# A change to a kernel

A Trainium2 kernel in raw Bass. Each change is traced through the code before it is run; then its result is given, and at the end why.

## The inputs

From the reference program:

~~~python
kernel_name = 'mk_gnn_preln_d2_gnn_r8_d529f2'
~~~

The reference program's inputs, by name, type and shape:

~~~text
x: float32 [6250, 512]
src: int32 [100000]
dst: int32 [100000]
L0_gnn_W: float32 [8, 512, 64]
L0_gnn_att_w: float32 [8, 128]
L1_gnn_norm1_g: float32 [512]
L1_gnn_norm1_b: float32 [512]
L1_gnn_norm2_g: float32 [512]
L1_gnn_norm2_b: float32 [512]
L1_gnn_W_conv: float32 [512, 512]
L1_gnn_b_conv: float32 [512]
L1_gnn_Wq: float32 [512, 512]
L1_gnn_Wk: float32 [512, 512]
L1_gnn_Wv: float32 [512, 512]
L1_gnn_Wo: float32 [512, 512]
L1_gnn_proj: float32 [256, 64]
~~~

## The kernel

This version passes the check below. Parts that the changes do not touch are left out, as marked.

~~~python
from contextlib import ExitStack
import concourse.bass as bass
from concourse import mybir
P = 128
F32 = mybir.dt.float32
BF16 = mybir.dt.bfloat16
I32 = mybir.dt.int32
I16 = mybir.dt.int16
ALU = mybir.AluOpType
ACT = mybir.ActivationFunctionType
AX_X = mybir.AxisListType.X
N = 6250
E = 100000
D = 512
KD = D // P
H, O = 8, 64
TILES = (N + P - 1) // P
LAST = N - (TILES - 1) * P
HO = O + 1
ACC_W = H * HO
# ... lines 21 to 25 left out
COLS = 1024
# ... lines 27 to 38 left out
PAD_SPAN = COLS // 4
assert N <= PAD_MINOR and 2 * (P - 1) + PAD_SPAN <= min(N, 1 << 10) and PAD_COLS <= PAD_SPAN
AD_W = 14 * D
assert EDGE_ROWS * EDGE_COLS == E and 2 * PAD_COLS >= LOT - 1 and 2 * TILES <= P and P * COLS == 1 << ALL_BITS
SB = COLS // P
LOTS = SB // 2
# ... lines 45 to 48 left out
CH = 2 * SB
# ... lines 50 to 55 left out
M = 256
# ... lines 57 to 61 left out
        self.sem, self.names, self.n = sem, list(names), 0
        self.at = {name: i + 1 for i, name in enumerate(self.names)}
        assert len(self.at) == len(self.names)
    def done(self, instruction, name):
        assert self.names[self.n] == name, (self.names[self.n], name)
        self.n += 1
        instruction.then_inc(self.sem, 1)
    def wait(self, engine, name):
        engine.wait_ge(self.sem, self.at[name])
def build(nc, x, src, dst, W0, att_w, norm1_g, norm1_b, norm2_g, norm2_b, W_conv, b_conv, Wq, Wk, Wv, Wo, proj, out):
    with ExitStack() as ctx:
# ... lines 73 to 76 left out
        def sem(name):
            return ctx.enter_context(nc.semaphore(name))
        v, s, g, pet = nc.vector, nc.scalar, nc.gpsimd, nc.tensor
# ... lines 80 to 83 left out
        x1_table = nc.dram_tensor("x1_table", (TILES * P, D), F32).ap()
        h1_table = nc.dram_tensor("h1_table", (TILES * P, D), F32).ap()
        acc = sb("acc", [P, TILES, ACC_W], F32)
        big = sb("big", [P, BIG_W], F32)
        minorA = sb("minorA", [P, SB, P], I16)
        minorB = sb("minorB", [P, SB, P], I16)
        nodeB = sb("nodeB", [P, SB, P], BF16)
        tables = sb("tables", [P, 2, LOTS, P], I32)
        tileA = tables[0:1, 0, :, :].rearrange("p a r -> p (a r)").rearrange("p (r a) -> p r a", a=LOTS)
        onehot = sb("onehot", [P, 2, SB, P], F32)
        onehotT0 = sb("onehotT0", [P, COLS], BF16)
# ... lines 95 to 98 left out
        def load_tiles(engine, table, row, first=0):
# ... lines 100 to 108 left out
        pad_keys = sb("pad_keys", [P, PAD_SPAN], I32)
        ones = sb("ones", [P, H], F32)
# ... lines 111 to 122 left out
        stat = sb("stat", [P, 4, TILES], F32)
# ... lines 124 to 130 left out
        small = sb("small", [P, 96], F32)
# ... lines 132 to 134 left out
        rows2_flat = part_of(SB * D, SB // 2 * D)
        ad_flat = part_of(SB * D + SB // 2 * D, AD_W)
        keys_flat = part_of(SB * D + SB // 2 * D + AD_W, 2 * COLS)
        wk_flat = part_of(SB * D + SB // 2 * D + AD_W + 2 * COLS, 2 * COLS)
        rows = rows_flat.rearrange("p (a b) -> p a b", b=D)
# ... lines 140 to 174 left out
        psA = pb("psA", [P, COLS], F32)
        psB = pb("psB", [P, COLS], F32)
        psCD = pb("psCD", [P, 3 * 512], F32)
        psC, psD = psCD[:, 0:COLS], psCD[:, COLS:3 * 512]
# ... lines 179 to 210 left out
        for flat, at in spaces.values():
# ... lines 212 to 218 left out
        dve_link = sem("dve_link")
# ... lines 220 to 244 left out
        hold = sem("hold")
        look_ready = sem("look_ready")
        done = sem("done")
        DENSE_PAIRS = TILES // 2
        CROSSINGS = 2 * (ALL_BITS - ROW_BITS)
        class Sort:
            def __init__(self, name, bufs, ps, copied, own_stages):
                self.bufs, self.ps, self.copied = bufs, ps, copied
                self.step, self.turned = sem("sort_step" + name), sem("turned" + name)
# ... lines 254 to 309 left out
        head_cols = acc_flat.rearrange("p (t h w) -> p t h w", t=TILES, w=HO)
# ... lines 311 to 324 left out
        x_in = [sem(f"x_in{q}") for q in range(4)]
        x_last = sem("x_last")
        zeroed = sem("zeroed")
        normed = sem("normed")
        moments = sem("moments")
        x1_ready = sem("x1_ready")
        x1_stored = sem("x1_stored")
        var1_ready = sem("var1_ready")
        rstd1_ready = sem("rstd1_ready")
        h1_ready = sem("h1_ready")
        h1_stored = [sem(f"h1_stored{q}") for q in range(4)]
        den_ready = sem("den_ready")
# ... lines 337 to 353 stand in the diff
        mean1, var1, dif1 = (keyX[:, 512 + 64 * n:512 + 64 * n + TILES] for n in range(3))
        def load_nodes(sp, r, q):
            sp.dma_start(nodes_all[:, q, :], slot_nodes[r, :].broadcast_to([P, COLS])).then_inc(row_loaded[q], 16)
        def load_masks(sp, b):
            sp.dma_start(breaks[:, b.k, 0:P], mask_table[bass.ds(b(P, 0), P), :]).then_inc(masks_in[b.k], 16)
            sp.dma_start(chunk_marks[0:H, b.k, :, :], chunk_table[:, bass.ds(b(CH, 0), CH)].unsqueeze(0)
                         .broadcast_to([H, 2, CH])).then_inc(masks_in[b.k], 16)
        def layer0_sync(sp):
            sp.wait_ge(slots_stored, 16 * (1 + H + 2))
            sp.wait_ge(look_ready, 1)
            for q in range(2):
                load_nodes(sp, slice(q, q + 1), q)
            for n in range(2):
                load_masks(sp, batch(n))
            def next_nodes(b, q):
                sp.wait_ge(onehotT_ready, b(2, q + 1))
                load_nodes(sp, bass.ds(b(2, q + 2), 1), q)
# ... lines 371 to 377 left out
            with sp.Fori(0, BATCHES // 2 - 1) as i:
# ... lines 379 to 386 left out
                sp.wait_ge(masks_in[k], 32 * ((BATCHES + 1 - k) // 2))
            sp.wait_ge(lot_added, ADD_CREDIT + ROWS * LOTS)
            for q in range(4):
# ... lines 390 to 414 stand in the diff
                for q in range(2):
                    pool.wait_ge(idx2, b(2, q + 1))
                    if under_sort and q == 1:
                        pool.wait_ge(sortB_done, 1)
                    for a in range(LOTS):
                        pool.wait_ge(lot_ps, b(LB, q * LOTS + a + 1))
                        pool.sem_inc(hold, 1)
                        for u in (2 * a, 2 * a + 1):
                            g.indirect_dma_start(ring[:, b.k, q * SB + u, :], None, feat_table,
                                                 bass.IndirectOffsetOnAxis(ap=idx[:, 2 * b.k + q, u:u + 1], axis=0)).then_inc(rows_arrived[b.k], 16)
# ... lines 425 to 427 left out
            with pool.Fori(1, BATCHES // 2) as i:
# ... lines 429 to 432 left out
            def scale_sums(t):
                row = head_cols[:, bass.ds(t, 1), :, 0:O].rearrange("p a h o -> p (a h) o")
                g.tensor_tensor(row, row, maxd[:, bass.ds(t, 1), :].rearrange("p a h -> p (a h)").unsqueeze(2)
                                .broadcast_to([P, H, O]), ALU.mult).then_inc(x_scaled, 1)
# ... lines 437 to 439 left out
        def layer0_scalar(act, link, links):
            def put_indices(minor_t, r, q, signal):
                s.copy(idx[:, q, :], minor_t[:, :, bass.ds(r, 1)].rearrange("p b a -> p (b a)")).then_inc(signal, 1)
# ... lines 443 to 447 left out
            def keep_onehot(b, q):
                act.wait_ge(turned_ps, b(2, q + 1))
                s.copy(onehot[:, q, :, :].rearrange("p b n -> p (b n)"), onehot_ps).then_inc(onehot_ready, 1)
# ... lines 451 to 465 left out
            def feed(b, this=None):
# ... lines 467 to 470 left out
                act.sem_inc(hold, 1)
                wait_count(act, weights_turned, b(1, 0))
                s.copy(dst_logit.rearrange("p (c h) -> p c h", h=H), ring[:, b.k, :, ACC_W:ROW_W]).then_inc(dst_kept, 1)
                act.wait_ge(logit_done, b(1, 1))
                s.copy(logit, logit_ps).then_inc(logit_kept, 1)
                keep_onehot(b, 0)
                for q in range(2):
                    put_indices(minorA, b(2, 4 + q), 2 * b.k + q, idx2)
# ... lines 479 to 487 left out
            for r in range(4):
                put_indices(minorA, r, r, idx2)
            keep_parts(batch(0))
            feed(batch(0))
            with act.Fori(0, BATCHES // 2) as i:
                for c in range(2):
# ... lines 494 to 547 stand in the diff
                dve.wait_ge(row_loaded[q], b(16, 16))
                wait_count(dve, turned_ps, b(2, q - 1))
                v.tensor_scalar(onehotT[q], nodes_all[:, q, :], iota_col[:, 0:1], None,
# ... lines 551 to 567 left out
            def carry_runs(b):
                continues, passes = chunk_marks[0:H, b.k, 0, :], chunk_marks[0:H, b.k, 1, :]
                now, last = running[0:H, b.k, :], running[0:H, 1 - b.k, CH:CH + 1]
                v.tensor_copy(now[:, 0:1], last).then_inc(carry_step, 1)
# ... lines 572 to 583 left out
            def find_tops(b):
# ... lines 585 to 596 left out
                v.tensor_tensor(drop[0:H, :], carry[0:H, 0:1], top[0:H, 0:1], ALU.subtract).then_inc(top_step, 1)
                after(6)
                v.tensor_tensor(top, logit, top, ALU.subtract).then_inc(top_step, 1)
            def make_factors(b):
                dve.wait_ge(factor_done, b(1, 1))
                v.scalar_tensor_tensor(factors[0:H, :], ident[0:H, 0:H], factor[0:H, 0:1], ident[0:H, 0:H],
                                       ALU.mult, ALU.subtract).then_inc(factors_ready, 1)
            def rescale(b, tile):
                dve.wait_ge(lot_added, b(LB, ADD_CREDIT))
                row = head_cols[:, bass.ds(tile, 1), :, :].rearrange("p a h w -> p (a h) w")
# ... lines 607 to 654 left out
            dve.sem_inc(lot_added, ADD_CREDIT)
# ... lines 656 to 659 left out
            with dve.Fori(0, BATCHES // 2) as i:
                for c in range(2):
                    pass_batch(Batch(i, c), Batch(i, c + 1))
            pass_batch(batch(BATCHES - 1), None)
            dve.wait_ge(lot_added, ADD_CREDIT + ROWS * LOTS)
# ... lines 665 to 739 stand in the diff
                pe.wait_ge(onehotT_ready, b(2, q + 1))
                if q == 0:
                    wait_count(pe, parts_kept, b(1, 0))
                    wait_count(pe, logit_kept, b(1, 0))
                for u in range(SB):
                    ins = pet.matmul(look_ps_of[:, q, u, :, :].rearrange("p n h -> p (n h)"),
                                     onehotT[q][:, u * P:(u + 1) * P],
                                     look[:, bass.ds(tiles[u // 2], 1), :, :].rearrange("p a n h -> p (a n h)"),
# ... lines 748 to 820 left out
            with pe.Fori(0, BATCHES // 2) as i:
# ... lines 822 to 827 left out
        Wc_s = blocks(ad_flat[:, 0:KD * D])
        Wq_s = blocks(ad_flat[:, 4 * D:8 * D])
        Wk_s = blocks(ad_flat[:, 8 * D:12 * D])
# ... lines 831 to 837 stand in the diff
        def scratch(width):
            at[0] += width
            assert at[0] <= TILES * ACC_W
            return acc_flat[:, at[0] - width:at[0]]
        attnT = scratch(KD * MAXN).rearrange("p (k n) -> p k n", k=KD)
        hT = rows2_flat[:, 2 * D:2 * D + KD * MAXN].rearrange("p (k n) -> p k n", k=KD)
        qT = nodes_all[:, :, :].rearrange("p q c -> p (q c)").bitcast(F32).rearrange("p (j n) -> p j n", j=KD)
# ... lines 845 to 847 left out
        uk = scratch(H * NT * M).rearrange("p (h t m) -> p h t m", h=H, t=NT)
# ... lines 849 to 873 left out
        SPE = Steps(sem("att_pe"), ["hT", "projT", "qT", "kT", "v0", "v1", "diag"] + [f"uk{h}" for h in hs] +
                    ["kmT", "kmB", "uq0", "uq1", "kv0"] +
                    [n for h in hs for n in [f"qfT{h}"] + ([f"uq{h + 2}"] if h < H - 2 else []) +
                     ([f"kv{h + 1}"] if h < H - 1 else []) + [f"at{h}"]] + ["aT", "wo", "last"])
        SACT = Steps(sem("att_act"), ["hT", "projT", "qT", "kT", "sq"] + [f"uk{h}" for h in hs] + [f"ek{h}" for h in hs] +
                     ["eq0", "eq1"] + [n for h in hs for n in [f"qfT{h}"] + ([f"eq{h + 2}"] if h < H - 2 else [])] +
                     ["aT", "wo"])
        SDVE = Steps(sem("att_dve"), ["ones", "v0", "v1", "diag", "sel", "ones_mat"] + [f"mk{h}" for h in range(4)] +
                     ["sums"] + [f"mk{h}" for h in range(4, H)] +
# ... lines 883 to 886 left out
                      [f"zd{h}", f"zr{h}", f"at{h}"]] + ["hat0", "hat1"])
        colsum = stat[:, 1, 0:8]
        vecs = alphas[:, :, :].rearrange("p t c -> p (t c)")
# ... lines 890 to 896 stand in the diff
        SHIFT_ROW = 9
        bn1_shift = sem("bn1_shift")
        bn1_ps = sem("bn1_ps")
        acc_cleared = sem("acc_cleared")
        rows_l1 = row_bufs((rows_flat, 4), (ad_flat[:, 6 * D:], 4), (rows2_flat, 2), (wk_flat, 2))
# ... lines 902 to 915 left out
        def lot1_sums(r, b):
            return (psA[:, 0:D], psA[:, D:2 * D], psB[:, 0:D], psB[:, D:2 * D], psD, psE[:, :])[(r.c * SB + b) % SUMS1]
# ... lines 918 to 975 left out
        x1_in = [sem(f"x1_in{n}") for n in range(AHEAD - 8)] + row_loaded + masks_in + x_in
# ... lines 977 to 982 left out
        scale_ps2, shift_ps2 = psB[:, 0:D], psB[:, D:2 * D]
        scale2, shift2, mean2, var2, sd2, g2c, b2c = (vecs[:, 28 + KD * n:28 + KD * (n + 1)] for n in range(7))
        spread2 = [ad_flat[:, (6 + n) * D:(7 + n) * D] for n in range(2)]
# ... lines 986 to 991 left out
        def wait_h1_stored(engine):
            for q in range(4):
                engine.wait_ge(h1_stored[q], 16 * (QUADS + (q == 0)))
        def load_attention(sp):
            for w, place in ((Wq, Wq_s), (Wk, Wk_s), (Wv, Wv_s)):
                sp.dma_start(place, w_by_block(w)).then_inc(Wqkv_loaded, 16)
            for u in range(2):
                sp.dma_start(proj_s[:, :, u, :], proj.rearrange("(t p) d -> p t d", p=P)).then_inc(proj_loaded, 16)
# ... lines 1000 to 1009 stand in the diff
            SPE.wait(sp, "wo")
            for vector, place in ((norm2_g, g2c), (norm2_b, b2c)):
                sp.dma_start(place, vector.rearrange("(k p) -> p k", p=P), allow_slow_non_contiguous=True).then_inc(g2_loaded, 16)
            sp.wait_ge(lot1_added, ADD1_CREDIT + ROWS1 * SB)
            for q in range(2):
                sp.dma_start(h_in[:, q, :], h1_table[q * P:(q + 1) * P, :]).then_inc(hc_in[q], 16)
            def load_x1(t):
                sp.dma_start(x1_places[t % AHEAD], x1_table[t * P:(t + 1) * P, :]).then_inc(x1_in[t % AHEAD], 16)
            for t in range(AHEAD):
                load_x1(t)
            with sp.Fori(0, DENSE_PAIRS - 1) as i:
                for q in range(2):
                    sp.wait_ge(y_ready, i * 2 + (q + 1))
                    sp.dma_start(h_in[:, q, :], h1_table[bass.ds(i * (2 * P) + (2 + q) * P, P), :]).then_inc(hc_in[q], 16)
            sp.wait_ge(y_ready, TILES - 2)
            sp.dma_start(h_in[:, 0, :], h1_table[(TILES - 1) * P:TILES * P, :]).then_inc(hc_in[0], 16)
# ... lines 1026 to 1034 left out
            for q in range(4):
                sp.wait_ge(out_stored[q], 16 * (QUADS + (q == 0)))
        def layer1_gpsimd(pool):
            pool.wait_ge(h1_ready, SCRATCH // ACC_W)
            pool.wait_ge(hA_ready, NT)
# ... lines 1040 to 1052 stand in the diff
                    for b in range(4 * hf, 4 * hf + 4):
                        g.indirect_dma_start(rows_l1[LOTS * r.place + b // 2][:, b % 2 * D:(b % 2 + 1) * D], None, h1_table,
                                             bass.IndirectOffsetOnAxis(ap=idx[:, r.place, b:b + 1], axis=0)).then_inc(h_arrived[r.place][hf], 16)
            for c in range(CYCLE):
                gather_row(Row(None, c))
            with pool.Fori(1, ROWS1 // CYCLE) as i:
# ... lines 1059 to 1066 left out
            def add_y(t, q, n=P):
                y = acc[0:n, bass.ds(t, 1), 0:D].rearrange("p a d -> p (a d)")
                g.tensor_tensor(ysum[0:n, :], ysum[0:n, :], y, ALU.add).then_inc(y_summed, 1)
                g.tensor_tensor(ysum2[0:n, :], ysum2[0:n, :], ysq[0:n, q, :], ALU.add).then_inc(y_summed, 1)
            with pool.Fori(0, DENSE_PAIRS) as i:
                for q in range(2):
                    pool.wait_ge(y_kept, i * 2 + (q + 1))
                    pool.sem_inc(hold, 1)
                    add_y(i * 2 + q, q)
                    pool.wait_ge(y_summed, i * 4 + (2 * q + 2))
                    pool.sem_inc(hold, 1)
# ... lines 1078 to 1086 left out
        def layer1_scalar(act, link, links, put_indices):
# ... lines 1088 to 1090 left out
            act.wait_ge(x1_stored, 16 * TILES)
            for h in hs:
                if h == 5:
                    act.wait_ge(bn1_step, 4)
                    s.activation(sd_c, var_c, ACT.Sqrt, bias=small[:, 0:1]).then_inc(bn1_sd, 1)
                SPE.wait(act, f"uk{h}")
                done(s.copy(uk[:, h, :, :].rearrange("p t m -> p (t m)"), (psA, psB)[h // 2 % 2][:, h % 2 * 512:h % 2 * 512 + 512]), f"uk{h}")
            SDVE.wait(act, "bk")
            SACT.wait(act, f"uk{H - 1}")
# ... lines 1100 to 1103 left out
            def exp_q(h):
                SDVE.wait(act, f"bq{h}")
                if h >= 2:
                    SPE.wait(act, f"qfT{h - 2}")
# ... lines 1108 to 1113 left out
            for h in hs:
                SPE.wait(act, f"qfT{h}")
                if h >= 2:
                    SPE.wait(act, f"at{h - 2}")
# ... lines 1118 to 1120 left out
            SPE.wait(act, "aT")
            done(s.copy(attnT.rearrange("p k n -> p (k n)"), psA[:, :]), "aT")
            SPE.wait(act, "wo")
            done(s.copy(hattn.rearrange("p t d -> p (t d)"), psB[:, :]), "wo")
            def next_indices(r):
                for u in range(2):
                    act.wait_ge(h_arrived[r.place][u], r.turn(64, 64))
                act.sem_inc(hold, 1)
                put_indices(minorB, r(1, RING1), r.place, idx3)
                act.wait_ge(counted1, r(1, 1))
                s.copy(counts[:, bass.ds(r(SB, 0), SB)], counts_ps).then_inc(counts_kept, 1)
            act.sem_inc(counts_kept, 1)
            each_row(act, 0, next_indices)
            act.wait_ge(deg_step, DEG_AT["countsT_ps"])
            s.copy(countsT[:, 0:(BLOCKS1 - 1) * P], countsT_ps[:, 0:(BLOCKS1 - 1) * P]).then_inc(deg_step, 1)
# ... lines 1136 to 1138 left out
            def turn_out(t, q, first=False):
# ... lines 1140 to 1142 left out
                s.copy(aggT[:, q, :], psC[:, q * 512:(q + 1) * 512]).then_inc(aggT_ready, 1)
            def keep_y(t, q, first=False):
                act.wait_ge(y_ready, t + 1)
                act.sem_inc(hold, 1)
                if not first:
                    act.wait_ge(y_summed, t * 2 - 2)
                s.activation(ysq[:, q, :], acc[:, bass.ds(t, 1), 0:D].rearrange("p a d -> p (a d)"),
                             ACT.Square).then_inc(y_kept, 1)
# ... lines 1151 to 1161 left out
            s.activation(sd2, var2, ACT.Sqrt, bias=small[:, 0:1]).then_inc(bn2_sd, 1)
        def layer1_vector(dve, link, links):
            done = SDVE.done
            dve.wait_ge(x1_stored, 16 * TILES)
            done(v.memset(values, 1.0), "ones")
            SDVE.wait(dve, "ones")
            for t, ps in enumerate((psD, psE)):
                SPE.wait(dve, f"v{t}")
                done(v.tensor_copy(values[:, t, :, 0:DH], ps[:, :].rearrange("p (h d) -> p h d", h=H)), f"v{t}")
            SPE.wait(dve, "diag")
# ... lines 1172 to 1176 left out
            def max_k(h):
                SACT.wait(dve, f"uk{h}")
                done(v.tensor_reduce(mxk[:, h:h + 1], uk[:, h, :, :].rearrange("p t m -> p (t m)"), AX_X, ALU.max), f"mk{h}")
            k = [0]
            def step(ins, wait=True):
# ... lines 1182 to 1187 left out
            dve.wait_ge(colsum_ps, 1)
            done(v.tensor_copy(colsum, psC[:, 0:8]), "sums")
            dve.wait_ge(vec_loaded, 32)
            SDVE.wait(dve, "sums")
# ... lines 1192 to 1201 left out
            v.tensor_copy(shift_wide, shift_c.unsqueeze(2).broadcast_to([P, KD, P])).then_inc(bn1_shift, 1)
            for h in range(5, H):
                max_k(h)
            SPE.wait(dve, "kmT")
# ... lines 1206 to 1208 left out
            SPE.wait(dve, "kmB")
# ... lines 1210 to 1212 left out
            def max_q(h):
                SPE.wait(dve, f"uq{h}")
# ... lines 1215 to 1219 left out
            def shift_k(h):
                SACT.wait(dve, f"ek{h}")
                done(v.tensor_scalar(uk[:, h, :, :], uk[:, h, :, :], M ** -0.5, KEPS, ALU.mult, ALU.add), f"kf{h}")
            def keep_kv(h):
                SPE.wait(dve, f"kv{h}")
                if h >= 2:
                    SPE.wait(dve, f"at{h - 2}")
# ... lines 1227 to 1232 left out
            def shift_q(h):
                SACT.wait(dve, f"eq{h}")
# ... lines 1235 to 1239 left out
            for h in hs:
# ... lines 1241 to 1247 left out
                SPE.wait(dve, f"at{h}")
# ... lines 1249 to 1257 left out
            dve.sem_inc(lot1_added, ADD1_CREDIT - 1)
# ... lines 1259 to 1266 left out
            SPE.wait(dve, "aT")
# ... lines 1268 to 1274 left out
            SPE.wait(dve, "wo")
            step(v.memset(acc_flat[:, SCRATCH:SCRATCH + KD * MAXN], 0.0))
            SPE.wait(dve, "last")
            step(v.memset(acc_flat[:, SELECT_AT:], 0.0))
            SACT.wait(dve, "wo")
# ... lines 1280 to 1282 left out
            dve.sem_inc(lot1_added, 1)
# ... lines 1284 to 1301 left out
            def average(t, q, first=False):
                if not first:
                    dve.wait_ge(aggT_ps, t - 1)
                v.tensor_scalar(aggn[:, q, :], acc[:, bass.ds(t, 1), 0:D].rearrange("p a d -> p (a d)"),
                                rdeg[:, bass.ds(t, 1)], None, ALU.mult).then_inc(aggn_ready, 1)
# ... lines 1307 to 1320 left out
            for t in range(NT):
                average(t + 2, t)
                link(make_y(t, t, 16, True))
                v.tensor_tensor(acc[:, t, 0:D], acc[:, t, 0:D], hattn[:, t, :], ALU.add).then_inc(y_ready, 1)
# ... lines 1325 to 1353 left out
            step2(v.tensor_tensor(shift2, b2c, shift2, ALU.subtract))
            on_diagonals(shift2, 1)
            dve.wait_ge(spread2_ps, 2)
            def finish(t, q, first=False):
                if not first:
                    dve.wait_ge(out_ready, t - 3)
                v.tensor_tensor(tbuf[:, q, :], acc[:, bass.ds(t, 1), 0:D].rearrange("p a d -> p (a d)"), scale_ps2,
# ... lines 1361 to 1365 left out
            with dve.Fori(1, QUADS) as i:
                for q in range(4):
                    finish(i * 4 + q, q)
            finish(TILES - 1, 0)
# ... lines 1370 to 1375 stand in the diff
                    ins = pet.transpose(psC[:, k * MAXN + t * P:k * MAXN + (t + 1) * P], hA[:, t, k * P:(k + 1) * P], ident)
            done(ins, "hT")
            pe.wait_ge(proj_loaded, 32)
# ... lines 1379 to 1384 stand in the diff
                if name == "kT":
                    SACT.wait(pe, "qT")
                for j in range(KD):
# ... lines 1388 to 1399 stand in the diff
                    for t in range(NT):
                        c = 512 + n * 16 + 4 * j + t
                        at = j * MAXN + t * P
# ... lines 1403 to 1409 stand in the diff
                j, o = h // 2, DH * (h % 2)
                for t in range(NT):
                    ins = pet.matmul(half_bank(h)[:, t * M:(t + 1) * M], tT[o:o + DH, j, t * P:(t + 1) * P],
                                     projT[o:o + DH, :], start=True, stop=True)
                done(ins, f"{name}{h}")
# ... lines 1415 to 1423 stand in the diff
            pe.wait_ge(bn1_shift, 1)
            pe.wait_ge(Wc_loaded, 16)
            SDVE.wait(pe, "v1")
            for k in range(KD):
                ins = pet.matmul(psE[:, :], shift_wide[:, k, :], Wc_s[:, k, :], start=(k == 0), stop=(k == KD - 1))
            ins.then_inc(bn1_ps, 1)
            SDVE.wait(pe, f"mk{H - 1}")
            done(pet.transpose(psC[0:H, 0:P], mxk, ident), "kmT")
            SDVE.wait(pe, "kmd")
            done(pet.matmul(psC[:, 512:512 + H], ones_mat[0:H, :], kmd[0:H, :], start=True, stop=True), "kmB")
            SACT.wait(pe, f"uk{H - 1}")
# ... lines 1435 to 1443 left out
            features(qT, 0, "uq")
            features(qT, 1, "uq")
            sum_kv(0)
            for h in hs:
                SDVE.wait(pe, f"qf{h}")
                if h >= 2:
                    SACT.wait(pe, f"qfT{h - 2}")
# ... lines 1451 to 1457 left out
                if h < H - 2:
                    if h + 2 >= 4:
                        SACT.wait(pe, f"eq{h - 2}")
# ... lines 1461 to 1463 left out
                SACT.wait(pe, f"qfT{h}")
# ... lines 1465 to 1476 left out
            SACT.wait(pe, f"eq{H - 1}")
# ... lines 1478 to 1481 left out
            SACT.wait(pe, "aT")
# ... lines 1483 to 1492 left out
            SACT.wait(pe, "wo")
# ... lines 1494 to 1549 left out
            for n, row in enumerate((scale_ps2, shift_ps2)):
                pe.wait_ge(diag2_ready, (n + 1) * KD)
                pet.matmul(row, ones_mat, spread2[n], start=True, stop=True).then_inc(spread2_ps, 1)
        N_CONST = 11
        @block.sync
        def _(sp):
# ... lines 1556 to 1568 left out
            sp.dma_start(acc[0:LAST, TILES - 1, 0:D], x[(TILES - 1) * P:N, :]).then_inc(x_loaded[2], 16)
            with sp.Fori(0, DENSE_PAIRS) as i:
                for q in range(2):
                    sp.wait_ge(feat_ready, i * 2 + (q + 1))
                    sp.dma_start(feat_table[bass.ds(i * (2 * P) + q * P, P), :], fbuf[:, q, :]).then_inc(feat_stored[q], 16)
# ... lines 1574 to 1610 left out
        def _(act):
            links = [0]
            def link(ins):
                links[0] += 1
                ins.then_inc(act_link, 1)
                act.wait_ge(act_link, links[0])
            act.wait_ge(consts, N_CONST)
            def statistics(function, column):
                for t in range(TILES):
                    if t in (0, 12, 24):
                        act.wait_ge(x_loaded[t // 12], 48 if t == 24 else 16)
                    if t >= 2:
                        act.wait_ge(act_link, links[0] - 1)
                    s.activation(junk[:, t % 2, :], acc[:, t, 0:D], function,
                                 accum_out=stat[:, column, t:t + 1]).then_inc(act_link, 1)
                    links[0] += 1
                act.wait_ge(act_link, links[0])
            statistics(ACT.Identity, 0)
            link(s.mul(stat[:, 1, :], stat[:, 0, :], -1.0 / D))
            for t in range(TILES):
                if t >= 2:
                    act.wait_ge(act_link, links[0] - 1)
                s.activation(junk[:, t % 2, :], acc[:, t, 0:D], ACT.Square, bias=stat[:, 1, t:t + 1],
                             accum_out=stat[:, 2, t:t + 1]).then_inc(act_link, 1)
                links[0] += 1
            act.wait_ge(act_link, links[0])
            s.activation(stat[:, 3, :], stat[:, 2, :], ACT.Sqrt, scale=1.0 / D, bias=small[:, 0:1]).then_inc(var_ready, 1)
            act.wait_ge(rstd_ready, 1)
            def make_h(t, q):
                s.activation(hbuf[:, q, :], acc[:, bass.ds(t, 1), 0:D].rearrange("p a d -> p (a d)"), ACT.Relu,
                             scale=stat[:, 3, bass.ds(t, 1)], bias=stat[:, 1, bass.ds(t, 1)]).then_inc(h_ready, 1)
            def copy_hT(t, q, first=False):
# ... lines 1643 to 1645 left out
                s.copy(hTbuf[:, q, :], psC[:, 0:D]).then_inc(hT_ready, 1)
# ... lines 1647 to 1662 left out
            def flip(srt, n):
                step, at = srt.plan[n]
                act.wait_ge(srt.step, step - 1)
                s.activation(srt.bufs[:, at, :], srt.bufs[:, at ^ 1, :], ACT.Identity,
                             scale=signs[:, n // 2 + 1:n // 2 + 2]).then_inc(srt.step, 1)
# ... lines 1668 to 1694 left out
        def _(dve):
            links = [0]
            def link(ins):
                links[0] += 1
                ins.then_inc(dve_link, 1)
                dve.wait_ge(dve_link, links[0])
# ... lines 1701 to 1808 left out
            def sort_both(first, last, begin=0, end=ROW_BITS):
                for m in range(first, last + 1):
                    for j in list(range(m - 1, -1, -1))[begin:end]:
                        dve.wait_ge(sortA.step, sortA.steps)
                        source, target = (both_keys[:, :, at * COLS:(at + 1) * COLS].rearrange(
# ... lines 1814 to 1937 left out
        def _(pe):
            pe.wait_ge(consts, N_CONST)
            def cross(srt, n):
                step, at = srt.plan[n]
# ... lines 1942 to 2031 left out
~~~

## The check

Each version is built for the chip and then run in the instruction-level simulator with its race detector on. The run must end, and the outputs must be finite and agree with the reference within bounds. A version can fail by a data race, a semaphore race, a deadlock, NaN or inf, wrong values, a read of memory that it has not written, or a refusal by the build. The simulator fills memory that was never written with NaN and refuses most reads of bytes that still belong to an earlier tile.

## Change 1, to the kernel above

~~~diff
--- before.py
+++ after.py
@@ -337,17 +337,27 @@
         x_scaled = sem("x_scaled")
         hA_ready = sem("hA_ready")
         squared = sem("squared")
-        sums_cleared = sem("sums_cleared")
+        sums_step = sem("sums_step")
         h_summed = sem("h_summed")
         sq_summed = sem("sq_summed")
         colsum_ps = sem("colsum_ps")
         xin = rows[:, 0:4, :]
-        xlast = rows[:, 4, :]
+        xlast = ad_flat[:, 12 * D:13 * D]
         hout = ad_flat[:, 0:4 * D].rearrange("p (q d) -> p q d", q=4)
         hsq = rows[:, 4:8, :]
-        hsum, hsqsum = rows[:, 0, :], rows[:, 1, :]
-        hsum_ps, hsqsum_ps = psA[:, 0:D], psB[:, 0:D]
+        odd_squares = onehotT0[:, :].bitcast(F32)
+        hsum_row = minorA[0:1, :, :].rearrange("p b r -> p (b r)").bitcast(F32)
+        hsqsum_row = tables[0:1, 0, :, :].rearrange("p a r -> p (a r)").bitcast(F32)
+        odd_squares_ps, hsum_ps, hsqsum_ps = psB[:, 0:D], psA[0:1, D:2 * D], psB[0:1, D:2 * D]
         sums_out = sem("sums_out")
+        squares_crossed = sem("squares_crossed")
+        GROUPS = [(0, 8), (8, 16), (16, 24), (24, 32), (32, 40), (40, 45), (45, TILES)]
+        STORE_LAG = 5
+        def group_of(t):
+            return next(n for n, (first, end) in enumerate(GROUPS) if first <= t < end)
+        def h1_store_slot(t):
+            first, end = GROUPS[group_of(t)]
+            return min(TILES - 1, end + STORE_LAG + (t - first) // 2)
         QUADS = TILES // 4
         assert TILES == 4 * QUADS + 1
         bnst = keyX[:, 0:6 * TILES].rearrange("p (t c) -> p t c", c=6)
@@ -390,25 +400,18 @@
                 sp.dma_start(xin[:, q, :], x[q * P:(q + 1) * P, :]).then_inc(x_in[q], 16)
             sp.wait_ge(zeroed, 1)
             sp.dma_start(xlast[0:LAST, :], x[(TILES - 1) * P:N, :]).then_inc(x_last, 16)
-            def store_x1(i, q):
-                sp.wait_ge(x1_ready, i * 4 + (q + 1))
-                sp.dma_start(x1_table[bass.ds(i * (4 * P) + q * P, P), :],
-                             acc[:, bass.ds(i * 4 + q, 1), 0:D].rearrange("p a d -> p (a d)")).then_inc(x1_stored, 16)
-            with sp.Fori(0, QUADS - 1) as i:
-                for q in range(4):
-                    store_x1(i, q)
-                    sp.dma_start(xin[:, q, :], x[bass.ds(i * (4 * P) + (4 + q) * P, P), :]).then_inc(x_in[q], 16)
-            for q in range(4):
-                store_x1(QUADS - 1, q)
-            sp.wait_ge(x1_ready, TILES)
-            sp.dma_start(x1_table[(TILES - 1) * P:TILES * P, :], acc[:, TILES - 1, 0:D]).then_inc(x1_stored, 16)
+            def store_h1(t):
+                sp.wait_ge(h1_ready, t + 1)
+                sp.dma_start(h1_table[t * P:(t + 1) * P, :], hout[:, t % 4, :]).then_inc(h1_stored[t % 4], 16)
             load_attention(sp)
-            with sp.Fori(0, QUADS) as i:
-                for q in range(4):
-                    sp.wait_ge(h1_ready, i * 4 + (q + 1))
-                    sp.dma_start(h1_table[bass.ds(i * (4 * P) + q * P, P), :], hout[:, q, :]).then_inc(h1_stored[q], 16)
-            sp.wait_ge(h1_ready, TILES)
-            sp.dma_start(h1_table[(TILES - 1) * P:TILES * P, :], hout[:, 0, :]).then_inc(h1_stored[0], 16)
+            for t in range(TILES):
+                sp.wait_ge(x1_ready, t + 1)
+                sp.dma_start(x1_table[t * P:(t + 1) * P, :], acc[:, t, 0:D]).then_inc(x1_stored, 16)
+                if t + 4 < TILES - 1:
+                    sp.dma_start(xin[:, t % 4, :], x[(t + 4) * P:(t + 5) * P, :]).then_inc(x_in[t % 4], 16)
+                for u in range(TILES):
+                    if h1_store_slot(u) == t:
+                        store_h1(u)
             layer1_sync(sp)
         def layer0_gpsimd(pool):
             def gather_batch(b, under_sort=False):
@@ -494,54 +497,47 @@
                     feed(Batch(i, c + 1), Batch(i, c))
             for a in range(OWN, LB):
                 weigh_late(batch(BATCHES - 1), a)
-            act.wait_ge(moments, 1)
-            s.activation(stat[:, 2, :], var1, ACT.Sqrt, bias=small[:, 0:1]).then_inc(var1_ready, 1)
-            act.wait_ge(rstd1_ready, 1)
             def make_h1(target, t):
-                return s.activation(target, acc[:, bass.ds(t, 1), 0:D].rearrange("p a d -> p (a d)"), ACT.Relu,
-                                    scale=stat[:, 3, bass.ds(t, 1)], bias=stat[:, 1, bass.ds(t, 1)])
-            def square_h1(q):
-                s.activation(hsq[:, q, :], hout[:, q, :], ACT.Square).then_inc(squared, 1)
-            for q in range(4):
-                make_h1(hout[:, q, :], q).then_inc(h1_ready, 1)
-                act.wait_ge(h1_ready, q + 1)
-                square_h1(q)
+                return s.activation(target, acc[:, t, 0:D], ACT.Relu, scale=stat[:, 3, t:t + 1], bias=stat[:, 1, t:t + 1])
+            def make_group(n):
+                first, end = GROUPS[n]
+                act.wait_ge(moments, n + 1)
+                s.activation(stat[:, 2, first:end], var1[:, first:end], ACT.Sqrt, bias=small[:, 0:1]).then_inc(var1_ready, 1)
+                act.wait_ge(rstd1_ready, n + 1)
+                for t in range(first, end):
+                    q = t % 4
+                    if t >= 4:
+                        act.wait_ge(h_summed, t - 3)
+                        act.wait_ge(h1_stored[q], 16 * (t // 4))
+                    make_h1(hout[:, q, :], t).then_inc(h1_ready, 1)
+                    act.wait_ge(h1_ready, t + 1)
+                    if t >= 4 and t % 2 == 0:
+                        act.wait_ge(squares_crossed, t // 2 - 1)
+                    if t >= 4 and t % 2 == 1:
+                        act.wait_ge(sq_summed, t // 2 - 1)
+                    s.activation(hsq[:, q, :], hout[:, q, :], ACT.Square).then_inc(squared, 1)
+            done = SACT.done
+            make_group(0)
             for n in range(NT):
                 make_h1(hA[:, n, :], n).then_inc(hA_ready, 1)
-            def make_quads(first, last):
-                with act.Fori(first, last) as i:
-                    for q in range(4):
-                        act.wait_ge(h_summed, i * 4 + (q - 3))
-                        act.wait_ge(h1_stored[q], i * 16)
-                        act.sem_inc(hold, 1)
-                        make_h1(hout[:, q, :], i * 4 + q).then_inc(h1_ready, 1)
-                        act.wait_ge(h1_ready, i * 4 + (q + 1))
-                        act.wait_ge(sq_summed, i * 4 + (q - 3))
-                        act.sem_inc(hold, 1)
-                        square_h1(q)
-            done = SACT.done
-            make_quads(1, 3)
+            make_group(1)
             SPE.wait(act, "hT")
             done(s.copy(hT.rearrange("p k n -> p (k n)"), psC[:, :]), "hT")
             SPE.wait(act, "projT")
             done(s.copy(projT, psE[:, 0:M]), "projT")
-            make_quads(3, 6)
+            make_group(2)
             SPE.wait(act, "qT")
             done(s.mul(qT.rearrange("p k n -> p (k n)"), psC[:, :], SCALE), "qT")
-            make_quads(6, 9)
+            make_group(3)
             SPE.wait(act, "kT")
             done(s.mul(kT.rearrange("p k n -> p (k n)"), psC[:, :], SCALE), "kT")
             SACT.wait(act, "kT")
             s.activation(q_squares, qT.rearrange("p j n -> p (j n)"), ACT.Square)
             done(s.activation(k_squares, kT.rearrange("p j n -> p (j n)"), ACT.Square), "sq")
-            make_quads(9, QUADS)
-            act.wait_ge(h_summed, TILES - 4)
-            act.wait_ge(h1_stored[0], 16 * QUADS)
-            act.sem_inc(hold, 1)
-            make_h1(hout[:, 0, :], TILES - 1).then_inc(h1_ready, 1)
-            act.wait_ge(h1_ready, TILES)
-            act.wait_ge(sq_summed, TILES - 4)
-            square_h1(0)
+            for n in range(4, len(GROUPS)):
+                make_group(n)
+            act.wait_ge(h_summed, TILES)
+            s.copy(hsum_row, hsum_ps).then_inc(sums_out, 1)
             layer1_scalar(act, link, links, put_indices)
         def layer0_vector(dve, link, links):
             def make_onehotT(b, q):
@@ -665,75 +661,65 @@
             v.memset(xlast, 0.0).then_inc(zeroed, 1)
             link(v.tensor_scalar(maxd[:, :, :], head_cols[:, :, :, O], 1e-30, None, ALU.max))
             v.reciprocal(maxd[:, :, :], maxd[:, :, :]).then_inc(den_ready, 1)
+            v.memset(odd_squares_ps, 0.0).then_inc(sums_step, 1)
+            dve.wait_ge(sums_step, 1)
             def make_x1(t, xt):
-                row = acc[:, bass.ds(t, 1), 0:D].rearrange("p a (h o) -> p (a h) o", h=H)
-                sums = head_cols[:, bass.ds(t, 1), :, 0:O].rearrange("p a h o -> p (a h) o")
+                row = acc[:, t, 0:D].rearrange("p (h o) -> p h o", h=H)
                 dve.wait_ge(x_scaled, t + 1)
-                v.scalar_tensor_tensor(row, sums, 0.0, xt.rearrange("p (h o) -> p h o", h=H), ALU.max,
+                v.scalar_tensor_tensor(row, head_cols[:, t, :, 0:O], 0.0, xt.rearrange("p (h o) -> p h o", h=H), ALU.max,
                                        ALU.add).then_inc(x1_ready, 1)
             def row_moments(t):
                 dve.wait_ge(x1_ready, t + 1)
-                dve.sem_inc(hold, 1)
-                v.bn_stats(bnst[:, bass.ds(t, 1), :].rearrange("p a c -> p (a c)"),
-                           acc[:, bass.ds(t, 1), 0:D].rearrange("p a d -> p (a d)")).then_inc(normed, 1)
-            for q in range(4):
-                dve.wait_ge(x_in[q], 16)
-                make_x1(q, xin[:, q, :])
-                if q > 0:
-                    row_moments(q - 1)
-            with dve.Fori(1, QUADS) as i:
-                for q in range(4):
-                    dve.wait_ge(x_in[q], i * 16 + 16)
-                    make_x1(i * 4 + q, xin[:, q, :])
-                    row_moments(i * 4 + (q - 1))
-            dve.wait_ge(x_last, 16)
-            make_x1(TILES - 1, xlast)
-            row_moments(TILES - 2)
-            row_moments(TILES - 1)
-            dve.wait_ge(normed, TILES)
-            link(v.tensor_tensor(mean1, bnst[:, :, 1], bnst[:, :, 4], ALU.add))
-            link(v.tensor_tensor(dif1, bnst[:, :, 1], bnst[:, :, 4], ALU.subtract))
-            link(v.tensor_tensor(dif1, dif1, dif1, ALU.mult))
-            link(v.tensor_tensor(var1, bnst[:, :, 2], bnst[:, :, 5], ALU.add))
-            link(v.tensor_scalar(var1, var1, 1.0 / D, None, ALU.mult))
-            v.scalar_tensor_tensor(var1, dif1, 0.25, var1, ALU.mult, ALU.add).then_inc(moments, 1)
-            dve.wait_ge(var1_ready, 1)
-            link(v.reciprocal(stat[:, 3, :], stat[:, 2, :]))
-            v.scalar_tensor_tensor(stat[:, 1, :], mean1, -0.5, stat[:, 3, :], ALU.mult, ALU.mult).then_inc(rstd1_ready, 1)
-            for total in (hsum_ps, hsqsum_ps):
-                v.memset(total, 0.0).then_inc(sums_cleared, 1)
-            def sum_h1(q):
-                v.tensor_tensor(hsum_ps, hsum_ps, hout[:, q, :], ALU.add).then_inc(h_summed, 1)
-            def sum_square(q):
-                v.tensor_tensor(hsqsum_ps, hsqsum_ps, hsq[:, q, :], ALU.add).then_inc(sq_summed, 1)
-            dve.wait_ge(sums_cleared, 2)
-            for q in range(4):
-                dve.wait_ge(h1_ready, q + 1)
-                if q > 0:
-                    dve.wait_ge(h_summed, q)
-                sum_h1(q)
-                dve.wait_ge(squared, q + 1)
-                if q > 0:
-                    dve.wait_ge(sq_summed, q)
-                sum_square(q)
-            with dve.Fori(1, QUADS) as i:
-                for q in range(4):
-                    dve.wait_ge(h1_ready, i * 4 + (q + 1))
-                    dve.wait_ge(h_summed, i * 4 + q)
-                    sum_h1(q)
-                    dve.wait_ge(squared, i * 4 + (q + 1))
-                    dve.wait_ge(sq_summed, i * 4 + q)
-                    sum_square(q)
-            dve.wait_ge(h1_ready, TILES)
-            dve.wait_ge(h_summed, TILES - 1)
-            sum_h1(0)
-            dve.wait_ge(squared, TILES)
-            dve.wait_ge(sq_summed, TILES - 1)
-            sum_square(0)
-            dve.wait_ge(h_summed, TILES)
-            v.tensor_copy(hsum, hsum_ps).then_inc(sums_out, 1)
-            dve.wait_ge(sq_summed, TILES)
-            v.tensor_copy(hsqsum, hsqsum_ps).then_inc(sums_out, 1)
+                v.bn_stats(bnst[:, t, :], acc[:, t, 0:D]).then_inc(normed, 1)
+            def group_moments(n, step):
+                first, end = GROUPS[n]
+                of = slice(first, end)
+                if step > 0:
+                    dve.wait_ge(dve_link, links[0])
+                if step == 0:
+                    dve.wait_ge(normed, end)
+                    v.tensor_tensor(dif1[:, of], bnst[:, of, 1], bnst[:, of, 4], ALU.subtract).then_inc(dve_link, 1)
+                    v.tensor_tensor(mean1[:, of], bnst[:, of, 1], bnst[:, of, 4], ALU.add).then_inc(dve_link, 1)
+                    v.tensor_tensor(var1[:, of], bnst[:, of, 2], bnst[:, of, 5], ALU.add).then_inc(dve_link, 1)
+                    links[0] += 3
+                if step == 1:
+                    v.scalar_tensor_tensor(dif1[:, of], dif1[:, of], 0.25, dif1[:, of], ALU.mult, ALU.mult).then_inc(dve_link, 1)
+                    links[0] += 1
+                if step == 2:
+                    v.scalar_tensor_tensor(var1[:, of], var1[:, of], 1.0 / D, dif1[:, of], ALU.mult, ALU.add).then_inc(moments, 1)
+                if step == 3:
+                    dve.wait_ge(var1_ready, n + 1)
+                    v.reciprocal(stat[:, 3, of], stat[:, 2, of]).then_inc(dve_link, 1)
+                    links[0] += 1
+                if step == 4:
+                    v.scalar_tensor_tensor(stat[:, 1, of], mean1[:, of], -0.5, stat[:, 3, of], ALU.mult, ALU.mult).then_inc(rstd1_ready, 1)
+            def sum_square(t):
+                dve.wait_ge(squared, t + 1)
+                if t > 1:
+                    dve.wait_ge(sq_summed, t // 2)
+                v.tensor_tensor(odd_squares_ps, odd_squares_ps, hsq[:, t % 4, :], ALU.add).then_inc(sq_summed, 1)
+            SQUARE_LAG = 15
+            for t in range(TILES + 5):
+                if t < TILES - 1:
+                    dve.wait_ge(x_in[t % 4], 16 * (t // 4 + 1))
+                    make_x1(t, xin[:, t % 4, :])
+                if t == TILES - 1:
+                    dve.wait_ge(x_last, 16)
+                    make_x1(t, xlast)
+                if 0 < t <= TILES:
+                    row_moments(t - 1)
+                for n, (first, end) in enumerate(GROUPS):
+                    if 0 <= t - end < 5:
+                        group_moments(n, t - end)
+                if t >= SQUARE_LAG and (t - SQUARE_LAG) % 2 == 1:
+                    sum_square(t - SQUARE_LAG)
+            for t in range(TILES + 5 - SQUARE_LAG, TILES):
+                if t % 2 == 1:
+                    sum_square(t)
+            dve.wait_ge(sq_summed, TILES // 2)
+            v.tensor_copy(odd_squares, odd_squares_ps).then_inc(sums_step, 1)
+            dve.wait_ge(squares_crossed, TILES // 2 + 2)
+            v.tensor_copy(hsqsum_row, hsqsum_ps).then_inc(sums_step, 1)
             layer1_vector(dve, link, links)
         def layer0_tensor(pe, turn_fields):
             def look_up(b, q, tiles):
@@ -831,7 +817,7 @@
         Wv_s = blocks(wk[:, :, :].rearrange("p a c -> p (a c)"))
         Wo_s = blocks(keys[:, :, :].rearrange("p a c -> p (a c)"))
         proj_s = rows2_flat[:, 0:2 * MT * DH].rearrange("p (t u d) -> p t u d", t=MT, u=2)
-        projT = rows2_flat[:, 256:256 + M]
+        projT = pad_keys[:, :].bitcast(F32)
         ones_mat = onehotT0[:, :].bitcast(F32)[:, 0:P]
         SCRATCH = 28 * ACC_W
         at = [SCRATCH]
@@ -890,7 +876,7 @@
         g1c, b1c = vecs[:, 0:KD], vecs[:, 4:4 + KD]
         mean_c, var_c, scale_c, shift_c, sd_c = (vecs[:, 8 + 4 * n:12 + 4 * n] for n in range(5))
         shift_rows, bias_rows = (ad_flat[:, (4 + n) * D:(5 + n) * D] for n in range(2))
-        shift_wide = rows2_flat[:, D:D + KD * P].rearrange("p (k m) -> p k m", k=KD)
+        shift_wide = minorA[:, :, :].rearrange("p b r -> p (b r)").bitcast(F32).rearrange("p (k m) -> p k m", k=KD)
         y_ps = psB[:, :].rearrange("p (q d) -> p q d", q=2)
         bn1_sd = sem("bn1_sd")
         bn1_step = sem("bn1_step")
@@ -1000,10 +986,11 @@
             for vector, place in ((norm1_g, g1c), (norm1_b, b1c)):
                 sp.dma_start(place, vector.rearrange("(k p) -> p k", p=P), allow_slow_non_contiguous=True).then_inc(vec_loaded, 16)
         def layer1_sync(sp):
-            sp.wait_ge(rstd1_ready, 1)
+            sp.wait_ge(rstd1_ready, len(GROUPS))
             sp.dma_start(Wo_s, w_by_block(Wo)).then_inc(Wo_loaded, 16)
             wait_h1_stored(sp)
-            sp.wait_ge(sums_out, 2)
+            sp.wait_ge(h_summed, TILES)
+            sp.wait_ge(squared, TILES)
             sp.dma_start(Wc_s, w_by_block(W_conv)).then_inc(Wc_loaded, 16)
             SPE.wait(sp, "kT")
             sp.dma_start(bias_rows, row_of(b_conv).broadcast_to([P, D])).then_inc(bc_loaded, 16)
@@ -1040,13 +1027,14 @@
             pool.wait_ge(x1_stored, 16 * TILES)
             g.memset(acc_flat[:, 0:SCRATCH], 0.0).then_inc(acc_cleared, 1)
             wait_h1_stored(pool)
-            pool.wait_ge(colsum_ps, 1)
+            pool.wait_ge(squares_crossed, TILES // 2 + 1)
+            pool.wait_ge(sq_summed, TILES // 2)
             SPE.wait(pool, "kT")
             pool.sem_inc(hold, 1)
             def gather_row(r):
                 pool.wait_ge(idx3, r(1, 1))
                 if r.i is None and r.c == RING1 - 1:
-                    SPE.wait(pool, "aT")
+                    SPE.wait(pool, "v1")
                 for hf in range(2):
                     pool.wait_ge(lot1_ps, r(SB, 4 * hf + 4))
                     pool.sem_inc(hold, 1)
@@ -1370,6 +1358,14 @@
         def layer1_tensor(pe):
             done = SPE.done
             pe.sem_inc(lot1_ps, LOT1_CREDIT)
+            def sum_tiles(first, end):
+                for t in range(first, end):
+                    pe.wait_ge(h1_ready, t + 1)
+                    pet.matmul(hsum_ps, ones[:, 0:1], hout[:, t % 4, :], start=(t == 0), stop=(t == TILES - 1)).then_inc(h_summed, 1)
+                    if t % 2 == 0:
+                        pe.wait_ge(squared, t + 1)
+                        pet.matmul(hsqsum_ps, ones[:, 0:1], hsq[:, t % 4, :], start=(t == 0), stop=False).then_inc(squares_crossed, 1)
+            sum_tiles(0, 8)
             pe.wait_ge(hA_ready, NT)
             for k in range(KD):
                 for t in range(NT):
@@ -1379,6 +1375,7 @@
             for t in range(MT):
                 ins = pet.transpose(psE[:, t * P:(t + 1) * P], proj_s[:, t, :, :].rearrange("p u d -> p (u d)"), ident)
             done(ins, "projT")
+            sum_tiles(8, 16)
             SACT.wait(pe, "hT")
             pe.wait_ge(Wqkv_loaded, 48)
             for w, name in ((Wq_s, "qT"), (Wk_s, "kT")):
@@ -1388,12 +1385,17 @@
                     for k in range(KD):
                         ins = pet.matmul(psC[:, j * MAXN:(j + 1) * MAXN], w[:, k, j * P:(j + 1) * P], hT[:, k, :],
                                          start=(k == 0), stop=(k == KD - 1))
-                done(ins, name)
+                    if j == KD - 1:
+                        done(ins, name)
+                    at = GROUPS[2 if name == "qT" else 3][0] + 2 * j
+                    sum_tiles(at, at + 2)
             SACT.wait(pe, "projT")
             for t, ps in enumerate((psD, psE)):
                 for k in range(KD):
                     ins = pet.matmul(ps[:, :], hT[:, k, t * P:(t + 1) * P], Wv_s[:, k, :], start=(k == 0), stop=(k == KD - 1))
                 done(ins, f"v{t}")
+                sum_tiles(32 + 2 * t, 34 + 2 * t)
+            sum_tiles(36, 40)
             SACT.wait(pe, "sq")
             for n in range(2):
                 for j in range(KD):
@@ -1403,7 +1405,7 @@
                         ins = pet.matmul(psC[:, c:c + 3:2], (q_squares, k_squares)[n][:, at:at + P], half[:, :],
                                          start=True, stop=True)
             done(ins, "diag")
-            pe.wait_ge(sums_out, 2)
+            sum_tiles(40, TILES)
             def half_bank(h):
                 return (psA, psB)[h // 2 % 2][:, h % 2 * 512:h % 2 * 512 + 512]
             def features(tT, h, name):
@@ -1415,9 +1417,15 @@
             for h in hs:
                 if h == 4:
                     for k in range(2 * KD):
-                        ins = pet.matmul(psC[:, k:k + 1], (hsum, hsqsum)[k // KD][:, (k % KD) * P:(k % KD + 1) * P],
-                                         ones[:, 0:1], start=True, stop=True)
+                        ins = pet.matmul(psC[:, k:k + 1], (hsum_row, hsqsum_row)[k // KD][:, (k % KD) * P:(k % KD + 1) * P],
+                                         ones[0:1, 0:1], start=True, stop=True)
                     ins.then_inc(colsum_ps, 1)
+                if h == 1:
+                    pe.wait_ge(sums_step, 2)
+                    pet.matmul(hsqsum_ps, ones[:, 0:1], odd_squares, start=False, stop=True).then_inc(squares_crossed, 1)
+                    pe.wait_ge(sums_out, 1)
+                if h == 3:
+                    pe.wait_ge(sums_step, 3)
                 if h >= 4:
                     SACT.wait(pe, f"uk{h - 4}")
                 features(kT, h, "uk")
~~~

### Trace

1. The hunks in order.
   - Semaphores and views: `sums_step` and `squares_crossed` are new. `xlast` moves to `ad_flat[:, 12 * D:13 * D]`. The sums become rows on partition 0 in psA bank 1 and psB bank 1, with odd squares in psB bank 0. `GROUPS` and `h1_store_slot` are new.
   - Sync: one unrolled loop stores x1 and h1 and loads x.
   - Scalar: `make_group(n)` replaces the quads and waits `moments`, `rstd1_ready`, `h_summed`, `h1_stored`, `squares_crossed` and `sq_summed`.
   - Vector: one loop of `TILES + 5` trips mixes x1, moments per group and odd squares.
   - Views `projT` and `shift_wide` move to `pad_keys` and `minorA`.
   - Layer 1 sync and gpsimd: the waits change.
   - Tensor: `sum_tiles` takes the row sums and the even squares; waits are added at h = 1 and h = 3.

2. Constants. N = 6250 gives TILES = 49 and QUADS = 12. The groups are 0-7, 8-15, 16-23, 24-31, 32-39, 40-44 and 45-48. Even tiles number 25 and odd tiles 24.

3. PSUM placement. `hsum_ps` is the second bank of psA, `odd_squares_ps` the first bank of psB, `hsqsum_ps` the second bank of psB. Do the features overwrite them? `half_bank(0)` is psA bank 0, which is free. h = 1 uses psA bank 1, after `pe.wait_ge(sums_out, 1)`. h = 2 uses psB bank 0, after `sums_step` reached 2, which marks the copy out. h = 3 uses psB bank 1, after `sums_step` 3. These close. DVE on psB bank 0 and PE on psB bank 1 are different banks, and the Trainium skill's page on PSUM permits that.

4. Accumulation flags. `hsqsum_ps` starts at t = 0 and every later matmul has `start=False`, the last one being the odd-square fold at h = 1. No other group opens in psB bank 1 meanwhile, so the bits stay set. `hsum_ps` is alone in its bank too.

5. Final counts of `squares_crossed`. 25 even matmuls and one fold give 26. DVE waits `TILES // 2 + 2` = 26 and Pool waits 25. Both can be met arithmetically if the streams get there. `ones_mat` shares `onehotT0` with `odd_squares`, but DVE passes 26 before `layer1_vector` begins, so that overwrite is ordered.

6. Sync loop. Tile 0's store slot is 8 + 5 + 0 = 13. Does SP block x loads that DVE needs for the first group? x for tile t + 4 is issued in SP trip t, before that trip's h1 stores; DVE trip 12 needs x 12, issued in SP trip 8. SP in trip 13 waits `h1_ready` 1, which needs the rstd of group 0 from DVE trip 12. That closes. At the far end tiles 32 and 33 have slot 45, and all of x has been issued by trip 43.

7. Tensor against scalar. Group 0 is summed by `sum_tiles(0, 8)` before the wait for `hA_ready`; ACT makes hA after group 0. Group 1's tile 12 needs `h_summed` 9, from `sum_tiles(8, 16)` after the hT transposes, which need only hA and proj. Groups 2 and 3 are summed in pairs between qT and kT blocks: ACT's tile 23 needs 20 sums, reached after j = 1. Group 4's sums follow v0 and v1, which need only earlier ACT work. No cycle lies here.

8. Scalar square waits. For odd t the wait is `sq_summed >= t // 2 - 1`. At t = 37 that is 17, the seventeenth odd tile being 33, which shares `hsq` slot 1 with 37. The value is the exact reuse count. For even t, `t // 2 - 1` counts tile t - 4 likewise.

9. Vector timing of odd squares. With `SQUARE_LAG = 15`, trip t sums tile t - 15 if that is odd, at the end of the trip. Tile 1 falls in trip 16, tile 31 in 46, tile 33 in 48, tile 35 in 50. In each trip `group_moments` runs before `sum_square`. Step 3 of group n falls in trip end + 3 and holds `dve.wait_ge(var1_ready, n + 1)`.

10. Can ACT always supply `var1_ready` by then? ACT posts it at the top of `make_group(n)`, after every square of group n - 1.
   - Group 1: step 3 in trip 19. ACT's tile 7 needs 2 odd sums, through tile 3, done in trip 18. Met.
   - Group 2: trip 27. Tile 15 needs 6 sums, through tile 11, trip 26. Met.
   - Group 3: trip 35. Tile 23 needs 10, through tile 19, trip 34. Met.
   - Group 4: trip 43. Tile 31 needs 14, through tile 27, trip 42. Met.
   - Group 5, five tiles, end 45: step 3 in trip 48. Tile 37 needs 17, through tile 33, at the end of trip 48; tile 39 needs 18, through tile 35, trip 50. Not met.

11. Following group 5. DVE enters trip 48 with 16 odd sums issued. It runs `make_x1` for tile 48, `row_moments(47)`, then step 3 with `var1_ready >= 6`. ACT has posted five. It is in `make_group(4)`, and before squaring tile 37 it waits `sq_summed >= 17`. The only printed increment is in DVE's `sum_square`, whose seventeenth call stands behind the blocked wait. Could another stream raise either count? Every printed `var1_ready` increment is the single Sqrt in `make_group`, and DVE waits in its queue order. Nothing breaks the cycle.

12. Does ACT reach that point? Tile 37 needs `h_summed` 34 and tile 33's store in SP trip 45, both available. Tile 36's square needs 17 even sums, from PE's tile 32. So ACT reaches square 37 and stops. The stop does not depend on relative speed, since it follows from program order alone.

13. Remaining places. `xlast` lies past the Wk block (8 to 12 D), and its memset is ordered by `zeroed`. `hsum_row` and `hsqsum_row` are written before the h = 4 matmuls through `sums_out` and `sums_step`. Contents of `ones` are set in left-out lines. No earlier fault shows. The forecast is a hang: DVE in trip 48 and ACT at tile 37 wait on each other on every schedule.

Verdict before the run: it deadlocks (chance of passing: 4 in 100).

### Result

The version deadlocked.

~~~text
DeadlockException: Deadlock detected!
simulate(): machine quiescent with 42 timeline(s) still parked — deadlock:
  core 0 I-1104: parked on SemWait { wait: SyncWait { sync_type: semaphore, id: 186, ant_name: Some("h1_stored0"), wait_mode: sem_ge_imm, wait_value: Some(208), wait_reg: None }, receive_overhead_ns: 8 }
  core 0 I-3094: parked on SemWait { wait: SyncWait { sync_type: semaphore, id: 196, ant_name: Some("sq_summed"), wait_mode: sem_ge_imm, wait_value: Some(17), wait_reg: None }, receive_overhead_ns: 8 }
  core 0 I-449: parked on SemWait { wait: SyncWait { sync_type: semaphore, id: 185, ant_name: Some("h1_ready"), wait_mode: sem_ge_imm, wait_value: Some(39), wait_reg: None }, receive_overhead_ns: 0 }
  core 0 I-5589: parked on SemWait { wait: SyncWait { sync_type: semaphore, id: 183, ant_name: Some("var1_ready"), wait_mode: sem_ge_imm, wait_value: Some(6), wait_reg: None }, receive_overhead_ns: 7 }
  core 0 I-9240: parked on SemWait { wait: SyncWait { sync_type: semaphore, id: 185, ant_name: Some("h1_ready"), wait_mode: sem_ge_imm, wait_value: Some(39), wait_reg: None }, receive_overhead_ns: 29 }
[cut]
~~~

## Trying a fix

Steps 10 and 11 found it: DVE is parked on `var1_ready` 6 before `sum_square(33)`, and ACT on `sq_summed` 17 at tile 37. Tile 35 must be summed by trip 47 and, for group 6, tile 39 by trip 51, so `SQUARE_LAG` may be at most 12.

~~~diff
--- before.py
+++ after.py
@@ -699,5 +699,5 @@
                     dve.wait_ge(sq_summed, t // 2)
                 v.tensor_tensor(odd_squares_ps, odd_squares_ps, hsq[:, t % 4, :], ALU.add).then_inc(sq_summed, 1)
-            SQUARE_LAG = 15
+            SQUARE_LAG = 12
             for t in range(TILES + 5):
                 if t < TILES - 1:
~~~

With lag 12, tiles 33, 35 and 39 are summed in trips 45, 47 and 51, ahead of the blocking waits in 48 and 52. The new risk is summing too early: tile 8n + 1 in an eight-tile group falls in trip end + 5, after step 4 in end + 4, and the store slots are early enough. The tail loop takes 43, 45 and 47, keeping 24 sums. A hidden race in the left-out layer 1 lines remains possible. Chance of passing: 82 in 100.

The patched version passed the check.

The run confirms that the cycle at `var1_ready` 6 is gone and shows no second fault; the patched version was not run on a chip. The patch cures the fault, as each needed sum now stands before the wait. It gives up three trips of distance between `make_x1` of a tile and its odd-square sum. By the same count a lag of 11 also closes, with tile 8n + 1 summed just after step 4; no run tried it.

## Why change 1 failed

The rule comes from the code: one queue issues in program order, so a wait must not stand in front of the increment that it needs. Before the change, DVE waited for the single Sqrt before any square was summed, and no later sum shared its loop with a wait for another Sqrt.

A chip would hang too, since no increment can come on any timing; the Trainium skill's page on debugging hangs lists unsatisfiable semaphore waits as a cause (not run).

The trace in hindsight. Steps 9 to 12 decided it, and they hold. Recounted, the needs of 2, 6, 10 and 14 for groups 1 to 4 are met in trips 18, 26, 34 and 42, each one trip before the wait, so only the shorter groups exposed the lag. The parked waits confirm step 12's claim that ACT reaches square 37. Step 13 rests in part on left-out lines for `ones`, and says so. The pass of the patched version supports the closings of steps 3 to 8 in the simulator, as the lines they rest on are unchanged.

To carry over. When a software-pipelined loop on one engine mixes lagged buffer releases with waits on another engine's grouped work, recount every group, above all a shorter one, to see that the releases needed stand before the wait.
